# A change to a kernel

A Trainium2 kernel in raw Bass. Each change is traced through the code before it is run; then its result is given, and at the end why.

## The inputs

From the reference program:

~~~python
kernel_name = 'mk_early_fusion_d2_tok_img256_r4_4976a1'
~~~

The reference program's inputs, by name, type and shape:

~~~text
x: float32 [4, 64, 128, 64]
txt: float32 [4, 77, 64]
L0_tok_W: float32 [64, 1152]
L0_attn_pre_g: float32 [64]
L0_attn_pre_b: float32 [64]
L0_attn_post_g: float32 [64]
L0_attn_post_b: float32 [64]
L0_attn_norm_w: float32 [2, 64]
L0_attn_inproj_w: float32 [2, 512, 64]
L0_attn_conv_w: float32 [2, 256, 1, 4]
L0_attn_conv_b: float32 [2, 256]
L0_attn_xproj_w: float32 [2, 48, 256]
L0_attn_dtproj_w: float32 [2, 256, 16]
L0_attn_dtproj_b: float32 [2, 256]
L0_attn_A_log: float32 [2, 256, 16]
L0_attn_D_param: float32 [2, 256]
L0_attn_outproj_w: float32 [2, 64, 256]
L0_attn_normf_w: float32 [64]
L0_ffn_gamma: float32 [64]
L0_ffn_beta: float32 [64]
L0_ffn_Wr: float32 [64, 8]
L0_ffn_br: float32 [8]
L0_ffn_W1: float32 [8, 64, 128]
L0_ffn_b1: float32 [8, 128]
L0_ffn_W2: float32 [8, 128, 64]
L0_ffn_b2: float32 [8, 64]
L1_attn_A: float32 [64]
L1_attn_Bv: float32 [64]
L1_attn_C: float32 [64, 48]
L1_attn_M: float32 [48, 8, 1]
L1_attn_M_phi_plus: float32 [24, 64, 64]
L1_attn_M_phi_minus: float32 [24, 64, 64]
L1_ffn_router_w1: float32 [64, 32]
L1_ffn_router_b1: float32 [32]
L1_ffn_router_w2: float32 [32, 6]
L1_ffn_router_b2: float32 [6]
L1_ffn_expert_w1: float32 [6, 64, 64]
L1_ffn_expert_b1: float32 [6, 64]
L1_ffn_expert_w2: float32 [6, 64, 64]
L1_ffn_expert_b2: float32 [6, 64]
L1_ffn_expert_w3: float32 [6, 64, 64]
L1_ffn_expert_b3: float32 [6, 64]
~~~

## The kernel

This version passes the check below. Parts that the changes do not touch are left out, as marked.

~~~python
import concourse.bass as bass
import concourse.mybir as mybir
import numpy as np
from contextlib import ExitStack
BATCH, CH, TIME, VARS = 4, 64, 128, 64
TXT = 77
PATCH, STRIDE = 16, 8
NPATCH = (TIME + STRIDE - PATCH) // STRIDE + 1
FREQ = PATCH // 2 + 1
F = 64
TOK = VARS * NPATCH + TXT
CHK = 3
TC = TOK // CHK
PAIRCOLS = 2 * TOK
TILES = -(-PAIRCOLS // 128)
PADCOLS = TILES * 128
EPS = 1e-5
D, NS, R, KC = 256, 16, 16, 4
LAYERS = 2
SLOTS = BATCH * CHK
SW = TC + 4
E0, HID0 = 8, 128
SS, KF, KX = 64, 24, 8
CL = 8
NCH = -(-TOK // CL)
AW = CL - 1 + NCH * CL + 1
E1N, RH = 6, 32
XW = (TIME + STRIDE) // 2 * VARS
UW = 2 * TC
BIG = 1e30
SERIES_BELOW = 1.0 / 64
PD = 12
SKIP_AT = 7
POOL_GATE_AT = 5
PE_PIECE_AT, ACT_PIECE_AT, DVE_PIECE_AT = (1, 3, 5), (2, 4, 6, 8, 11), (7, 14, 18, 24, 26, 28)
V_PREG, V_PREB, V_POSTG, V_POSTB, V_NFW, V_G0, V_B0, V_RB1, V_A, V_BV = range(10)
M_CB, M_DTB, M_D, M_NW, M_A = 0, 2, 4, 6, 7
MCOLS = M_A + 2 * NS
W_U, W_G, W_X, W_DT, W_O, W_C = 0, 512, 768, 1024, 1280, 1664
W_SIZE = W_C + MCOLS + 1
V_EPS, V_EPS2 = 10, 11
V_SIZE = 12
C_SIZE = 416 + V_SIZE
E0_SIZE, E1_SIZE, ATT_SIZE = 2728, 3365, 400
def fusion_program(nc, t):
    fp32, bf16 = mybir.dt.float32, mybir.dt.bfloat16
    ALU, ACT, AX = mybir.AluOpType, mybir.ActivationFunctionType, mybir.AxisListType
    ds = bass.ds
    ctx = ExitStack()
    with ctx:
        def sb(name, shape, dt=fp32):
            return ctx.enter_context(nc.sbuf_tensor(name, shape, dt))
        def sem(name):
            return ctx.enter_context(nc.semaphore(name))
        H = sb("H", [128, PAIRCOLS])
        Z = sb("Z", [128, PADCOLS])
        big1 = sb("big1", [128, (2 * SLOTS + 1) * UW])
        X = big1[:, 0:BATCH * XW].rearrange("p (b m) -> p b m", b=BATCH)
        U = big1[:, 0:(SLOTS + 1) * UW]
        SG = big1[:, (SLOTS + 1) * UW:]
        QB = big1[:, 0:2 * F * SS].rearrange("p (s q e) -> p s q e", s=SS, q=2)
        ZS = big1[:, 2 * F * SS:(2 * F + NCH) * SS].rearrange("p (c s) -> p c s", s=SS)
        big2 = sb("big2", [128, NCH * 128])
        HB = big2[:, 0:2 * NS * TC].rearrange("p (j t) -> p j t", j=2 * NS)
        cut = [2 * NS * TC]
        def scan_buffer(n):
            cut[0] += n
            return big2[:, cut[0] - n:cut[0]]
# ... lines 69 to 72 left out
        bcs = [scan_buffer(184).bitcast(bf16)[:, 0:TC] for _ in range(2)]
        dt_ = [scan_buffer(UW) for _ in range(2)]
        dtu = [scan_buffer(UW), sb("dtu1", [128, UW])[:, :]]
        SH = big2[:, :].rearrange("p (b s c) -> p b s c", b=2, s=SS)
        ZT = big2[:, :].rearrange("p (b g m) -> p b g m", b=2, m=128)
        hn2 = sb("hn2", [128, max(SLOTS * SW, BATCH * AW)])
        LG = hn2[:, 0:AW * BATCH].rearrange("p (q b w) -> p q b w", q=2, b=2)
# ... lines 80 to 85 left out
        xdt = nb[:, 3 * TC:3 * TC + UW]
        spl = nb[:, 6 * TC:6 * TC + UW]
        res = nb[:, 5 * TC:6 * TC]
        prod[3], dbu[3] = nb[:, 2 * TC:3 * TC], nb[:, 8 * TC:9 * TC]
        cst = sb("cst", [128, C_SIZE])
        ident, center, mean = (cst[:, 128 * i:128 * i + 128] for i in range(3))
        selc, vec = cst[:, 384:416], cst[:, 416:416 + V_SIZE]
# ... lines 93 to 95 left out
        sel = sb("sel", [128, 32], bf16)
        mw = [sb(f"mw{l}", [128, W_SIZE]) for l in range(LAYERS)]
        psum = ctx.enter_context(nc.psum_tensor("psum", [128, 4096], fp32))
        e0 = big1[:, 0:E0_SIZE]
        w1z = big1[:, 0:2048].rearrange("p (e q h) -> p e q h", e=E0, q=2)
# ... lines 101 to 109 left out
        wtb = big2[:, 11008:11008 + PADCOLS // 2].bitcast(bf16)
# ... lines 111 to 131 left out
        def wu(l):
            return mw[l][:, W_U:W_U + 512].rearrange("p (k d) -> p k d", k=2)
        def wx(l):
            return mw[l][:, W_X:W_X + 256].rearrange("p (k m) -> p k m", k=2)
        def wo(l, half, par):
            at = W_O + 192 * half + 64 * (1 - par)
            return mw[l][:, at:at + 128]
        def bank(i, n=TC):
            return psum[:, 512 * i:512 * i + n]
        def col(l, i):
            return mw[l][:, W_C + i:W_C + i + 1]
# ... lines 143 to 153 left out
        a_exp, scaled, zsq, shifted, mats_ready, tap_step, sp_exp, sp_ln = (
            sem(n) for n in ("a_exp", "scaled", "zsq", "shifted", "mats_ready", "tap_step",
                             "sp_exp", "sp_ln"))
        spare = sem("spare")
        e0_loaded, e1_loaded, att_loaded = sem("e0_loaded"), sem("e1_loaded"), sem("att_loaded")
        logits, wtok_ready, wt_mm, wt_copied, wt_cast = (sem(n) for n in (
            "logits", "wtok_ready", "wt_mm", "wt_copied", "wt_cast"))
        wt_split, r_step, r_exp, wtok_zero = (sem(n) for n in (
            "wt_split", "r_step", "r_exp", "wtok_zero"))
        h1_ready, gelu_done, wrep, hs_done, e_out, h_e0 = (sem(n) for n in (
            "h1_ready", "gelu_done", "wrep", "hs_done", "e_out", "h_e0"))
# ... lines 165 to 176 left out
        T_SMALL = 1500
# ... lines 178 to 180 left out
        proj_ready, silu_done = sem("proj_ready"), sem("silu_done")
        outp_ready, z_updated = sem("outp_ready"), sem("z_updated")
        pre_mm, pre_act, bc_cast, pre_dve = sem("pre_mm"), sem("pre_act"), sem("bc_cast"), sem("pre_dve")
# ... lines 184 to 187 left out
        CR_SCAN, CR_DBU, CR_HC, CR_YACC, CR_CC, CR_YOUT = 4, 4, 4, 4, 2, 3
        SETUP = 16 * 6
# ... lines 190 to 209 left out
        def scan_pool(pool, l):
            with pool.Fori(0, 2) as bp:
                for si in range(6):
                    s = 6 * bp + si
                    S = 12 * l + s
# ... lines 215 to 230 left out
        def _(pool):
            nc.gpsimd.memset(hn2[:, :], 0.0).then_inc(zeroed, 1)
            nc.gpsimd.memset(Z[:, PAIRCOLS:], 0.0).then_inc(zeroed, 1)
            for l in range(LAYERS):
                scan_pool(pool, l)
            pool.wait_ge(z_updated, 15)
            nc.gpsimd.memset(wtok, 0.0).then_inc(wtok_zero, 1)
            nc.gpsimd.memset(hn2[:, 0:BATCH * AW], 0.0).then_inc(lg_zero, 1)
            pool.wait_ge(h_e0, 8)
            nc.gpsimd.memset(big1[:, 0:2 * F * SS], 0.0).then_inc(qb_zero, 1)
            pool.wait_ge(h_att, 22)
            nc.gpsimd.memset(wtok, 0.0).then_inc(wtok_zero, 1)
# ... lines 243 to 256 left out
        def rms_pe(pe, l):
            use = 1 + l
            with pe.Fori(0, 2) as bp:
# ... lines 260 to 264 left out
                for c in range(3):
                    pe.wait_ge(tap_step, 32 * l + 16 * bp + (4, 10, 16)[c])
                    for par in range(2):
                        slot = 6 * bp + 3 * par + c
                        for w in range(4):
                            i = 8 * c + 4 * par + w
                            pe.wait_ge(silu_done, 48 * l + 24 * bp + i + 1)
                            half, steps = w % 2, (2 if w < 2 else 1)
                            for k in range(steps):
                                wt = (wu(l)[:, k, 128 * half:128 * half + 128] if w < 2 else
                                      mw[l][:, W_G + 128 * half:W_G + 128 * half + 128])
                                last = nc.tensor.matmul(bank(6 + w % 2), wt,
                                                        hn2[:, ds(slot * SW + 3 - 2 * k, TC)],
                                                        start=(k == 0), stop=(k == steps - 1))
                            last.then_inc(proj_ready, 1)
        def pre_pe(pe, l, slot, piece):
            p = 13 * l + slot
            if piece == 0:
                pe.wait_ge(pre_act, 3 * p + 1)
                for k in range(2):
                    last = nc.tensor.matmul(bank(7), wx(l)[:, k, :],
                                            U[:, ds(slot * UW + k * TC, TC)],
                                            start=(k == 0), stop=(k == 1))
            else:
                pe.wait_ge(pre_act, 3 * p + piece + 1)
                if piece == 1:
                    pe.wait_ge(bc_cast, p + 1)
                last = nc.tensor.matmul(
                    bank(7), mw[l][:, W_DT + 128 * (piece - 1):W_DT + 128 * piece], ssmf,
                    start=True, stop=True)
            last.then_inc(pre_mm, 1)
        def rep_b(pe, l, s, n, q):
            S = 12 * l + s
            pe.wait_ge(dbu_done, 32 * S + 2 * n - 2 + CR_DBU)
            if n == 0 or n == NS:
                pe.wait_ge(pre_dve, PD * (13 * l + s + (n // NS)) + 4)
            q = (q + n // NS) % 2
            nc.tensor.matmul(bank(2 + n % 2), sel[:, n % NS:n % NS + 1].broadcast_to([128, 128]),
                             bcs[q], start=True, stop=True).then_inc(brep, 1)
        def rep_c(pe, l, s, n, q):
            pe.wait_ge(ccopied, 193 * l + 16 * s + n + CR_CC)
            q = (q + n // NS) % 2
            m = NS + n % NS
            nc.tensor.matmul(bank(4), sel[:, m:m + 1].broadcast_to([128, 128]),
                             bcs[q], start=True, stop=True).then_inc(crep, 1)
        def scan_pe(pe, l):
            pe.wait_ge(silu_done, 48 * (l + 1) + 2)
            for piece in range(3):
                pre_pe(pe, l, 0, piece)
            rep_b(pe, l, 0, 0, 0)
            rep_c(pe, l, 0, 0, 0)
            rep_b(pe, l, 0, 1, 0)
            with pe.Fori(0, 2) as bp:
                for si in range(6):
                    s, q = 6 * bp + si, si % 2
                    S = 12 * l + s
                    for n in range(NS):
                        rep_c(pe, l, s, n + 1, q)
                        rep_b(pe, l, s, n + 2, q)
                        if n in PE_PIECE_AT:
                            pre_pe(pe, l, s + 1, PE_PIECE_AT.index(n))
                        for half in range(2):
                            j = 2 * n + half
                            pe.wait_ge(hc_done, 32 * S + j + 1 + CR_HC)
                            if n == 0:
                                pe.wait_ge(y_out, 2 * S + half - 1 + CR_YOUT)
                            nc.tensor.matmul(bank(half), ident, prod[j % 4], start=(n == 0),
                                             stop=(n == NS - 1)).then_inc(y_acc, 1)
                            if n == SKIP_AT:
                                nc.tensor.matmul(bank(half), diag[:, half, :],
                                                 U[:, ds(s * UW + half * TC, TC)], start=False,
                                                 stop=False)
        def out_pe(pe, l):
            pe.wait_ge(gated, 13 * (l + 1) + 1)
            pe.wait_ge(da_ready, 388 * (l + 1))
            with pe.Fori(0, 2) as bp:
                for c in range(3):
                    pe.wait_ge(z_updated, 6 * l + 3 * bp + c - 2 + 3)
                    for i in range(4):
                        par, half = i // 2, i % 2
# ... lines 345 to 349 left out
        def spread_pe(pe, use):
            pe.wait_ge(wtok_ready, use + 1)
            for g in range(TILES):
                last = nc.tensor.matmul(psum[:, 512 + 128 * g:640 + 128 * g], wtok[:, g, :], ident,
                                        start=True, stop=True, skip_group_check=True)
            last.then_inc(wt_mm, 1)
        def experts0_pe(pe):
            pe.wait_ge(wt_split, 4)
            with pe.Fori(0, 3) as kk:
                for r in range(2):
# ... lines 360 to 362 left out
                    nc.tensor.matmul(bank(4 + r), b2bd, wtf[:, cols], start=True, stop=False,
                                     skip_group_check=True)
                    def down(u):
                        pe.wait_ge(hs_done, 16 * k + u + 1 + 4)
                        par = u % 2
                        nc.tensor.matmul(psum[64 * par:64 * par + 64,
                                              512 * (4 + r):512 * (4 + r) + TC],
                                         w2s[:, u // 2, :], hsc[u % 4], start=False, stop=u >= 14,
                                         skip_group_check=True).then_inc(e_out, 1)
                    for u in range(16):
                        e, par = u // 2, u % 2
                        pe.wait_ge(gelu_done, 16 * k + u - 1 + 2)
                        nc.tensor.matmul(bank(u % 2), w1z[:, e, par, :], Z[:, cols], start=True,
                                         stop=True).then_inc(h1_ready, 1)
                        pe.wait_ge(hs_done, 16 * k + u - 1 + 4)
                        i = 8 * par + e
                        nc.tensor.matmul(bank(2 + u % 2), sel[:, i:i + 1].broadcast_to([128, 128]),
                                         wtb[:, cols], start=True, stop=True).then_inc(wrep, 1)
                        if u >= 2:
                            down(u - 2)
                    down(14)
                    down(15)
        def experts1_pe(pe):
            pe.wait_ge(wt_split, 8)
            pe.wait_ge(sel2_ready, 1)
            with pe.Fori(0, 3) as kk:
                for r in range(2):
                    k = 2 * kk + r
                    cols = ds(k * TC, TC)
                    pe.wait_ge(h_e1, k + 1)
                    nc.tensor.matmul(bank(6 + r), b3bd, wtf[:, cols], start=True, stop=False)
                    def second(e):
                        pe.wait_ge(a1_done, 6 * k + e + 1 + 2)
                        pe.wait_ge(a2_done, 6 * k + e - 1 + 2)
                        nc.tensor.matmul(bank(2 + e % 2), w123[:, 1, e, :], hid[e % 2], start=True,
                                         stop=True).then_inc(l2_ready, 1)
                        pe.wait_ge(hs1_done, 6 * k + e - 1 + 2)
                        nc.tensor.matmul(bank(4 + e % 2), sel2[:, e, :], wtb[:, cols], start=True,
                                         stop=True).then_inc(wrep1, 1)
                    def third(e):
                        pe.wait_ge(hs1_done, 6 * k + e + 1 + 2)
                        nc.tensor.matmul(bank(6 + r), w123[:, 2, e, :], hsc[2 + e % 2], start=False,
                                         stop=e == E1N - 1).then_inc(e1_out, 1)
                    for e in range(E1N + 2):
                        if e < E1N:
                            pe.wait_ge(a1_done, 6 * k + e - 1 + 2)
                            nc.tensor.matmul(bank(e % 2), w123[:, 0, e, :], Z[:, cols], start=True,
                                             stop=True).then_inc(l1_ready, 1)
                        if 1 <= e <= E1N:
                            second(e - 1)
                        if e >= 2:
                            third(e - 2)
# ... lines 415 to 425 left out
            def q_group(g):
                if g >= 4:
                    pe.wait_ge(q_even, g - 3)
                    pe.wait_ge(q_odd, g - 3)
                for e in range(8):
                    for q in range(2):
                        at = 512 * (2 + g % 4) + SS * e
                        last = nc.tensor.matmul(psum[64 * q:64 * q + 64, at:at + SS],
                                                mv[:, 8 * g + e, :], ct, start=True, stop=True,
                                                skip_group_check=True)
                last.then_inc(q_mm, 1)
# ... lines 437 to 498 left out
            def token_outputs(bp):
                pe.wait_ge(zt_copied, 18 * (bp + 1))
                for g in range(NCH // 2):
                    at = 512 * (2 + 3 * bp) + 16 * g
                    last = nc.tensor.matmul(psum[:, at:at + 16], ZT[:, bp, g, :], apair,
                                            start=True, stop=True, skip_group_check=True)
                last.then_inc(f_out, 1)
# ... lines 506 to 591 left out
        def root_act(act, g, c, scale, bias):
            act.wait_ge(var_ready, g + c + 1)
            nc.scalar.activation(lnv[c], bank(3 + c), ACT.Ln, bias=col_eps(bias),
                                 scale=scale).then_inc(ln_done, 1)
            act.wait_ge(ln_done, g + c + 1)
            nc.scalar.activation(rstd[c], lnv[c], ACT.Exp, scale=-0.5).then_inc(rstd_ready, 1)
        def col_eps(v):
            return vec[:, V_EPS:V_EPS + 1] if v == EPS else vec[:, V_EPS2:V_EPS2 + 1]
        def norm_act(act, cn, rn, scale, bias):
            with act.Fori(0, 2) as bp:
                for c in range(3):
                    act.wait_ge(centered, 6 * cn + 3 * bp + c + 1)
                    nc.scalar.activation(sq[c], bank(c), ACT.Square).then_inc(squared, 1)
                for c in range(3):
                    root_act(act, 6 * rn + 3 * bp, c, scale, bias)
        def rms_act(act, l):
            use = 1 + l
            with act.Fori(0, 2) as bp:
# ... lines 610 to 612 left out
                for c in range(3):
                    for par in range(2):
                        slot = 6 * bp + 3 * par + c
                        for w in range(4):
                            i = 8 * c + 4 * par + w
                            half = w % 2
                            act.wait_ge(proj_ready, 48 * l + 24 * bp + i + 1)
                            dst = (U if w < 2 else SG)[:, ds(slot * UW + half * TC, TC)]
                            if w < 2:
                                nc.scalar.activation(dst, bank(6 + w % 2), ACT.Silu,
                                                     bias=col(l, M_CB + half)).then_inc(silu_done, 1)
                            else:
                                nc.scalar.activation(dst, bank(6 + w % 2),
                                                     ACT.Silu).then_inc(silu_done, 1)
                nc.scalar.preload_act_table_set("natural_log_exp_and_others")
        def pre_act_piece(act, l, slot, q, piece):
            p = 13 * l + slot
            if piece == 0:
                act.wait_ge(pre_mm, 3 * p + 1)
                nc.scalar.activation(ssmf, bank(7), ACT.Identity).then_inc(pre_act, 1)
                nc.scalar.activation(bcs[q], bank(7), ACT.Identity).then_inc(bc_cast, 1)
            elif piece < 3:
                act.wait_ge(pre_mm, 3 * p + piece + 1)
                half = piece - 1
                nc.scalar.activation(xdt[:, half * TC:(half + 1) * TC], bank(7), ACT.Identity,
                                     bias=col(l, M_DTB + half)).then_inc(pre_act, 1)
            elif piece == 3:
                act.wait_ge(pre_dve, PD * p + 5)
                nc.scalar.activation(spl, spl, ACT.Exp).then_inc(sp_exp, 1)
            else:
                act.wait_ge(pre_dve, PD * p + 9)
                nc.scalar.activation(spl, spl, ACT.Ln, bias=1.0).then_inc(sp_ln, 1)
        def decay(act, l, s, j, q):
            S = 12 * l + s
            n, half = j // 2, j % 2
            act.wait_ge(scanned, 32 * S + 2 * l + j - 1 + CR_SCAN)
            nc.scalar.activation(bank(5 + j % 2), dt_[q][:, half * TC:(half + 1) * TC], ACT.Exp,
                                 scale=col(l, M_A + half * NS + n)).then_inc(da_ready, 1)
        def copy_c(act, l, s, n):
            act.wait_ge(crep, 193 * l + 16 * s + n + 1)
            act.wait_ge(hc_done, 32 * (12 * l + s) + 2 * n - 2 + CR_HC)
            nc.scalar.activation(csb[n % 2], bank(4), ACT.Identity).then_inc(ccopied, 1)
        def scan_act(act, l):
            for piece in range(5):
                pre_act_piece(act, l, 0, 0, piece)
            act.wait_ge(pre_dve, PD * 13 * l + 11)
            for j in range(4):
                decay(act, l, 0, j, 0)
                if j == 1:
                    copy_c(act, l, 0, 0)
            with act.Fori(0, 2) as bp:
                for si in range(6):
                    s, q = 6 * bp + si, si % 2
                    S = 12 * l + s
                    for n in range(1, NS):
                        if n > 1:
                            decay(act, l, s, 2 * n, q)
                        copy_c(act, l, s, n)
                        if n > 1:
                            decay(act, l, s, 2 * n + 1, q)
                        if n in ACT_PIECE_AT:
                            pre_act_piece(act, l, s + 1, 1 - q, ACT_PIECE_AT.index(n))
                    act.wait_ge(pre_dve, PD * (13 * l + s + 1) + 11)
                    for j in range(2):
                        decay(act, l, s + 1, j, 1 - q)
                    copy_c(act, l, s + 1, 0)
                    for half in range(2):
                        act.wait_ge(y_acc, 32 * S + 31 + half + CR_YACC)
                        act.wait_ge(gated, 13 * l + s + 2)
                        nc.scalar.activation(y1[:, half * TC:(half + 1) * TC], bank(half),
                                             ACT.Identity).then_inc(y_out, 1)
                        decay(act, l, s + 1, 2 + half, 1 - q)
        def top2_act(act, use):
            act.wait_ge(r_step, t["r_top"][use])
            d = rt[:, T_SMALL + 36 * 4:T_SMALL + 36 * 5]
            nc.scalar.activation(d, d, ACT.Exp).then_inc(r_exp, 1)
        def spread_act(act, use):
            act.wait_ge(wt_mm, use + 1)
            nc.scalar.activation(wtf, psum[:, 512:512 + PADCOLS], ACT.Identity).then_inc(
                wt_copied, 1)
            nc.scalar.activation(wtb, psum[:, 512:512 + PADCOLS], ACT.Identity).then_inc(wt_cast, 1)
        def filter_act(act):
            act.wait_ge(qb_zero, 1)
            def q_even_group(g):
                act.wait_ge(q_mm, g + 1)
                nc.scalar.activation(QB[0:64, :, 0, 8 * g:8 * g + 8], psum[
                    0:64, 512 * (2 + g % 4):512 * (3 + g % 4)].rearrange("p (e s) -> p s e", e=8),
                    ACT.Identity).then_inc(q_even, 1)
            for g in range(8):
                q_even_group(g)
# ... lines 703 to 824 left out
        def rms_dve(dve, l, then):
# ... lines 826 to 835 left out
            with dve.Fori(0, 2) as bp:
# ... lines 837 to 841 left out
                for c in range(3):
                    dve.wait_ge(rstd_ready, g + c + 1)
                    for par in range(2):
# ... lines 845 to 847 left out
                        if c > 0:
                            dve.wait_ge(tap_step, at)
                            nc.vector.tensor_copy(
                                hn2[:, ds(slot * SW + 1, 3)],
                                hn2[:, ds((slot - 1) * SW + TC + 1, 3)]).then_inc(tap_step, 1)
                            dve.wait_ge(tap_step, at + 1)
                        for tap in range(2):
                            nc.vector.tensor_tensor(
# ... lines 856 to 858 left out
        def pre_dve_piece(dve, l, slot, q, piece):
            p = 13 * l + slot
            b = bcs[q]
            lo, hi = slice(64, 128), slice(96, 128)
            if piece == 0:
                dve.wait_ge(bc_cast, p + 1)
                dve.wait_ge(pre_act, 3 * p + 2)
                nc.vector.tensor_tensor(res[lo], ssmf[lo], b[lo], ALU.subtract).then_inc(pre_dve, 1)
                dve.wait_ge(pre_dve, PD * p + 1)
                nc.vector.tensor_copy(b[lo], res[lo]).then_inc(pre_dve, 1)
                dve.wait_ge(pre_dve, PD * p + 2)
                nc.vector.tensor_tensor(res[hi], res[hi], b[hi], ALU.subtract).then_inc(pre_dve, 1)
                dve.wait_ge(pre_dve, PD * p + 3)
                nc.vector.tensor_copy(b[hi], res[hi]).then_inc(pre_dve, 1)
            elif piece == 1:
                dve.wait_ge(pre_act, 3 * p + 4)
                nc.vector.tensor_scalar(spl, xdt, 40.0, None, ALU.min).then_inc(pre_dve, 1)
            elif piece == 2:
                dve.wait_ge(sp_exp, p + 1)
                tmp = dtu[q]
                nc.vector.tensor_scalar(tmp, spl, 1.0 / 3.0, -0.5, ALU.mult,
                                        ALU.add).then_inc(pre_dve, 1)
                dve.wait_ge(pre_dve, PD * p + 6)
                nc.vector.tensor_tensor(tmp, tmp, spl, ALU.mult).then_inc(pre_dve, 1)
                dve.wait_ge(pre_dve, PD * p + 7)
                nc.vector.scalar_tensor_tensor(dt_[q], tmp, 1.0, spl, ALU.add,
                                               ALU.mult).then_inc(pre_dve, 1)
                dve.wait_ge(pre_dve, PD * p + 8)
                nc.vector.tensor_scalar(tmp, spl, SERIES_BELOW, None, ALU.is_ge).then_inc(pre_dve, 1)
            elif piece == 3:
                dve.wait_ge(sp_ln, p + 1)
                nc.vector.tensor_tensor(spl, spl, xdt, ALU.max).then_inc(pre_dve, 1)
            elif piece == 4:
                nc.vector.copy_predicated(dt_[q], dtu[q].bitcast(mybir.dt.int32),
                                          spl).then_inc(pre_dve, 1)
            else:
                dve.wait_ge(pre_dve, PD * p + 11)
                nc.vector.tensor_tensor(dtu[q], dt_[q], U[:, ds(slot * UW, UW)],
                                        ALU.mult).then_inc(pre_dve, 1)
        def drive(dve, l, s, j, q):
            S = 12 * l + s
            n, half = j // 2, j % 2
            dve.wait_ge(brep, 194 * l + 16 * s + n + 1)
            dve.wait_ge(scanned, 32 * S + 2 * l + j - 3 + CR_SCAN)
            if j == 0:
                dve.wait_ge(pre_dve, PD * (13 * l + s) + 12)
            nc.vector.tensor_tensor(dbu[j % 4],
                                    dtu[q][:, half * TC:(half + 1) * TC], bank(2 + n % 2),
                                    ALU.mult).then_inc(dbu_done, 1)
        def scan_dve(dve, l):
            dve.wait_ge(silu_done, 48 * (l + 1) + 2)
            for piece in range(6):
                if piece == 4:
                    dve.wait_ge(pre_dve, PD * 13 * l + 10)
                    nc.vector.memset(ringc[:, 31:32], 0.0).then_inc(spare, 1)
                pre_dve_piece(dve, l, 0, 0, piece)
            with dve.Fori(0, 2) as bp:
                for si in range(6):
                    s, q, first = 6 * bp + si, si % 2, si % 3 == 0
                    S = 12 * l + s
                    drive(dve, l, s, 0, q)
                    for j in range(2 * NS):
                        if j == DVE_PIECE_AT[4]:
                            dve.wait_ge(pre_dve, PD * (13 * l + s + 1) + 10)
                        if j + 1 < 2 * NS:
                            drive(dve, l, s, j + 1, q)
                        dve.wait_ge(da_ready, 388 * l + 32 * s + j + 1)
                        dve.wait_ge(dbu_done, 32 * S + j + 1 + CR_DBU)
                        nc.vector.tensor_tensor_scan(
                            HB[:, j, :], bank(5 + j % 2), dbu[j % 4],
                            0.0 if first else HB[:, j, TC - 1:TC], ALU.mult,
                            ALU.add).then_inc(scanned, 1)
                        if j in DVE_PIECE_AT:
                            pre_dve_piece(dve, l, s + 1, 1 - q, DVE_PIECE_AT.index(j))
            dve.wait_ge(da_ready, 388 * l + 386)
            nc.vector.memset(ringc[:, 30:31], 0.0).then_inc(scanned, 2)
        def out_dve(dve, l):
            with dve.Fori(0, 2) as bp:
                for c in range(3):
                    dve.wait_ge(outp_ready, 6 * l + 3 * bp + c + 1)
                    z = Z[:, ds(bp * TOK + c * TC, TC)]
                    nc.vector.tensor_tensor(z, z, bank(c), ALU.add).then_inc(z_updated, 1)
        r_count = [0]
        def route_dve(dve, use, n, br, idx):
            G = 2 * TILES
            def then(ins):
                r_count[0] += 1
                ins.then_inc(r_step, 1)
                dve.wait_ge(r_step, r_count[0])
            def wide(i):
                return rt[:, 288 * i:288 * i + G * n].rearrange("p (g e) -> p g e", e=n)
            def small(i):
                return rt[:, T_SMALL + 36 * i:T_SMALL + 36 * i + 36]
            def spread(v):
                return v.unsqueeze(2).broadcast_to([128, G, n])
# ... lines 954 to 965 left out
            def first(src, m, oh):
                then(nc.vector.tensor_reduce(small(m), src, AX.X, ALU.max))
                then(nc.vector.tensor_tensor(eq, src, spread(small(m)), ALU.is_equal))
                then(nc.vector.tensor_tensor(eq, eq, row(idx), ALU.mult))
                then(nc.vector.tensor_reduce(small(3), eq, AX.X, ALU.max))
                then(nc.vector.tensor_tensor(oh, eq, spread(small(3)), ALU.is_equal))
# ... lines 972 to 1000 left out
            def then(ins):
                n[0] += 1
                ins.then_inc(a_step, 1)
                dve.wait_ge(a_step, n[0])
# ... lines 1005 to 1020 left out
        def filter_dve(dve):
# ... lines 1022 to 1057 left out
            for i in range(CL):
                n = NCH if i < TOK - CL * (NCH - 1) else NCH - 1
                dve.wait_ge(taps_mm, i + 1)
                for bp in range(2):
                    at = bp * TOK + i
                    h = H[:, at:at + CL * (n - 1) + 1:CL]
                    nc.vector.tensor_tensor(h, h, psum[:, 512 * (4 + i % 2) + NCH * bp:
                                                       512 * (4 + i % 2) + NCH * bp + n],
                                            ALU.add).then_inc(h_att, 1)
            for bp in range(2):
                for g in range(18):
# ... lines 1069 to 1074 left out
                for c in range(3):
                    n = min(512, TOK - 512 * c)
                    h = H[:, bp * TOK + 512 * c:bp * TOK + 512 * c + n]
                    nc.vector.tensor_tensor(h, h, bank(2 + 3 * bp + c, n),
                                            ALU.add).then_inc(h_att, 1)
        @block.vector
        def _(dve):
            steps = [0]
            def then(ins):
                steps[0] += 1
                ins.then_inc(dve_step, 1)
                dve.wait_ge(dve_step, steps[0])
            for i, (ring, count) in enumerate(((scanned, CR_SCAN), (dbu_done, CR_DBU),
                                               (hc_done, CR_HC), (y_acc, CR_YACC),
                                               (ccopied, CR_CC), (y_out, CR_YOUT), (normed, 3),
                                               (silu_done, 2), (z_updated, 3), (pre_act, 1),
                                               (gated, 1), (gelu_done, 2), (hs_done, 4),
                                               (e_out, 4), (h_e0, 2), (a1_done, 2), (a2_done, 2),
                                               (l2_ready, 2), (hs1_done, 2), (e1_out, 2),
# ... lines 1094 to 1147 left out
            with dve.Fori(0, 3) as kk:
                for r in range(2):
# ... lines 1150 to 1157 left out
                    h = H[:, ds(k * TC, TC)]
                    nc.vector.tensor_tensor(h, h, bank(6 + r), ALU.add).then_inc(h_e1, 1)
def _layout(i):
    a = {k: np.asarray(v) for k, v in i.items()}
# ... lines 1162 to 1174 left out
    cst = np.zeros((128, C_SIZE), f4)
# ... lines 1176 to 1182 left out
                 (V_B0, "L0_ffn_beta")):
        cst[:, 416 + v] = dup(a[n])
    cst[:, 416 + V_EPS], cst[:, 416 + V_EPS2] = EPS, EPS * EPS
    d["cst"] = cst
    d["txt"] = a["txt"].reshape(2, 2, TXT, F).transpose(1, 3, 0, 2).reshape(128, 2 * TXT)
    inp = np.zeros((128, 2048), f4)
    for l in range(LAYERS):
# ... lines 1190 to 1215 left out
        rows = slice(64 * q, 64 * q + 64)
# ... lines 1217 to 1229 left out
        rows = slice(64 * q, 64 * q + 64)
# ... lines 1231 to 1256 left out
def kernel(**inputs):
# ... lines 1258 to 1262 left out
    t = {k: nc.dram_tensor("in_" + k, v.shape, _mybir.dt.float32, kind="ExternalInput").ap()
         for k, v in arrays.items()}
    t["out"] = nc.dram_tensor("out_h", (128, PAIRCOLS), _mybir.dt.float32,
# ... lines 1266 to 1271 left out
~~~

## The check

Each version is built for the chip and then run in the instruction-level simulator with its race detector on. The run must end, and the outputs must be finite and agree with the reference within bounds. A version can fail by a data race, a semaphore race, a deadlock, NaN or inf, wrong values, a read of memory that it has not written, or a refusal by the build. The simulator fills memory that was never written with NaN and refuses most reads of bytes that still belong to an earlier tile. The race detector takes semaphore waits and drains, with what follows from them, as order. Queue order serves between TensorE's matmuls and transposes, except in the row-tile case below; on another engine it does not order a compute instruction's write after an earlier compute instruction's read, whatever the distance. It also counts as data races, when nothing orders them, two engines on one PSUM bank and 32-partition quadrant, reads included; two matmuls from different row tiles of one tiling mode into one bank and quadrant; and two Pool instructions in which different Q7 cores both read or both write the same 16 partitions, the cores being counted from each operand's start partition. A wait on an engine's compute instruction covers its earlier compute instructions. Most reads of SBUF or PSUM bytes last written under another tensor's name are refused, padding included.

## Change 1, to the kernel above

~~~diff
--- before.py
+++ after.py
@@ -28,18 +28,21 @@
 XW = (TIME + STRIDE) // 2 * VARS
 UW = 2 * TC
 BIG = 1e30
+LEAD = 3.0 ** (-1 / 3)
 SERIES_BELOW = 1.0 / 64
-PD = 12
+PD = 7
 SKIP_AT = 7
 POOL_GATE_AT = 5
-PE_PIECE_AT, ACT_PIECE_AT, DVE_PIECE_AT = (1, 3, 5), (2, 4, 6, 8, 11), (7, 14, 18, 24, 26, 28)
+PE_PIECE_AT = (0, 2, 4)
+ACT_PIECE_AT = (1, 2, 4, 6, 5, 9, 5, 7, 8, 10, 11, 12, 13, 14)
+DVE_PIECE_AT = (8, 15, 22, 23, 28, 29, 30)
 V_PREG, V_PREB, V_POSTG, V_POSTB, V_NFW, V_G0, V_B0, V_RB1, V_A, V_BV = range(10)
 M_CB, M_DTB, M_D, M_NW, M_A = 0, 2, 4, 6, 7
 MCOLS = M_A + 2 * NS
 W_U, W_G, W_X, W_DT, W_O, W_C = 0, 512, 768, 1024, 1280, 1664
 W_SIZE = W_C + MCOLS + 1
-V_EPS, V_EPS2 = 10, 11
-V_SIZE = 12
+V_EPS, V_EPS2, V_LNA, V_CUT = 10, 11, 12, 13
+V_SIZE = 14
 C_SIZE = 416 + V_SIZE
 E0_SIZE, E1_SIZE, ATT_SIZE = 2728, 3365, 400
 def fusion_program(nc, t):
@@ -154,6 +157,7 @@
         a_exp, scaled, zsq, shifted, mats_ready, tap_step, sp_exp, sp_ln = (
             sem(n) for n in ("a_exp", "scaled", "zsq", "shifted", "mats_ready", "tap_step",
                              "sp_exp", "sp_ln"))
+        sp_abs = sem("sp_abs")
         spare = sem("spare")
         e0_loaded, e1_loaded, att_loaded = sem("e0_loaded"), sem("e1_loaded"), sem("att_loaded")
         logits, wtok_ready, wt_mm, wt_copied, wt_cast = (sem(n) for n in (
@@ -269,11 +273,12 @@
                         for w in range(4):
                             i = 8 * c + 4 * par + w
                             pe.wait_ge(silu_done, 48 * l + 24 * bp + i + 1)
+                            at = bank((0, 1, 6, 7)[w])
                             half, steps = w % 2, (2 if w < 2 else 1)
                             for k in range(steps):
                                 wt = (wu(l)[:, k, 128 * half:128 * half + 128] if w < 2 else
                                       mw[l][:, W_G + 128 * half:W_G + 128 * half + 128])
-                                last = nc.tensor.matmul(bank(6 + w % 2), wt,
+                                last = nc.tensor.matmul(at, wt,
                                                         hn2[:, ds(slot * SW + 3 - 2 * k, TC)],
                                                         start=(k == 0), stop=(k == steps - 1))
                             last.then_inc(proj_ready, 1)
@@ -288,7 +293,7 @@
             else:
                 pe.wait_ge(pre_act, 3 * p + piece + 1)
                 if piece == 1:
-                    pe.wait_ge(bc_cast, p + 1)
+                    pe.wait_ge(bc_cast, 3 * p + 1)
                 last = nc.tensor.matmul(
                     bank(7), mw[l][:, W_DT + 128 * (piece - 1):W_DT + 128 * piece], ssmf,
                     start=True, stop=True)
@@ -297,7 +302,7 @@
             S = 12 * l + s
             pe.wait_ge(dbu_done, 32 * S + 2 * n - 2 + CR_DBU)
             if n == 0 or n == NS:
-                pe.wait_ge(pre_dve, PD * (13 * l + s + (n // NS)) + 4)
+                pe.wait_ge(bc_cast, 3 * (13 * l + s + (n // NS)) + 3)
             q = (q + n // NS) % 2
             nc.tensor.matmul(bank(2 + n % 2), sel[:, n % NS:n % NS + 1].broadcast_to([128, 128]),
                              bcs[q], start=True, stop=True).then_inc(brep, 1)
@@ -308,7 +313,7 @@
             nc.tensor.matmul(bank(4), sel[:, m:m + 1].broadcast_to([128, 128]),
                              bcs[q], start=True, stop=True).then_inc(crep, 1)
         def scan_pe(pe, l):
-            pe.wait_ge(silu_done, 48 * (l + 1) + 2)
+            pe.wait_ge(silu_done, 48 * (l + 1) + 4)
             for piece in range(3):
                 pre_pe(pe, l, 0, piece)
             rep_b(pe, l, 0, 0, 0)
@@ -369,17 +374,20 @@
                                               512 * (4 + r):512 * (4 + r) + TC],
                                          w2s[:, u // 2, :], hsc[u % 4], start=False, stop=u >= 14,
                                          skip_group_check=True).then_inc(e_out, 1)
-                    for u in range(16):
-                        e, par = u // 2, u % 2
-                        pe.wait_ge(gelu_done, 16 * k + u - 1 + 2)
-                        nc.tensor.matmul(bank(u % 2), w1z[:, e, par, :], Z[:, cols], start=True,
-                                         stop=True).then_inc(h1_ready, 1)
-                        pe.wait_ge(hs_done, 16 * k + u - 1 + 4)
-                        i = 8 * par + e
-                        nc.tensor.matmul(bank(2 + u % 2), sel[:, i:i + 1].broadcast_to([128, 128]),
-                                         wtb[:, cols], start=True, stop=True).then_inc(wrep, 1)
-                        if u >= 2:
-                            down(u - 2)
+                    for e in range(E0):
+                        for par in range(2):
+                            u = 2 * e + par
+                            pe.wait_ge(gelu_done, 16 * k + u - 1 + 2)
+                            nc.tensor.matmul(bank(u % 2), w1z[:, e, par, :], Z[:, cols], start=True,
+                                             stop=True).then_inc(h1_ready, 1)
+                            pe.wait_ge(hs_done, 16 * k + u - 1 + 4)
+                            i = 8 * par + e
+                            nc.tensor.matmul(bank(2 + u % 2),
+                                             sel[:, i:i + 1].broadcast_to([128, 128]),
+                                             wtb[:, cols], start=True, stop=True).then_inc(wrep, 1)
+                        if e >= 1:
+                            down(2 * e - 2)
+                            down(2 * e - 1)
                     down(14)
                     down(15)
         def experts1_pe(pe):
@@ -619,29 +627,44 @@
                             act.wait_ge(proj_ready, 48 * l + 24 * bp + i + 1)
                             dst = (U if w < 2 else SG)[:, ds(slot * UW + half * TC, TC)]
                             if w < 2:
-                                nc.scalar.activation(dst, bank(6 + w % 2), ACT.Silu,
+                                nc.scalar.activation(dst, bank((0, 1, 6, 7)[w]), ACT.Silu,
                                                      bias=col(l, M_CB + half)).then_inc(silu_done, 1)
                             else:
-                                nc.scalar.activation(dst, bank(6 + w % 2),
+                                nc.scalar.activation(dst, bank((0, 1, 6, 7)[w]),
                                                      ACT.Silu).then_inc(silu_done, 1)
                 nc.scalar.preload_act_table_set("natural_log_exp_and_others")
         def pre_act_piece(act, l, slot, q, piece):
             p = 13 * l + slot
+            half = piece % 2
+            cols = slice(half * TC, (half + 1) * TC)
             if piece == 0:
                 act.wait_ge(pre_mm, 3 * p + 1)
                 nc.scalar.activation(ssmf, bank(7), ACT.Identity).then_inc(pre_act, 1)
+            elif piece == 1:
                 nc.scalar.activation(bcs[q], bank(7), ACT.Identity).then_inc(bc_cast, 1)
-            elif piece < 3:
-                act.wait_ge(pre_mm, 3 * p + piece + 1)
-                half = piece - 1
-                nc.scalar.activation(xdt[:, half * TC:(half + 1) * TC], bank(7), ACT.Identity,
+            elif piece < 4:
+                act.wait_ge(pre_mm, 3 * p + piece)
+                nc.scalar.activation(xdt[:, cols], bank(7), ACT.Identity,
                                      bias=col(l, M_DTB + half)).then_inc(pre_act, 1)
-            elif piece == 3:
-                act.wait_ge(pre_dve, PD * p + 5)
-                nc.scalar.activation(spl, spl, ACT.Exp).then_inc(sp_exp, 1)
+            elif piece < 6:
+                rows = (slice(64, 128), slice(96, 128))[half]
+                act.wait_ge(pre_dve, PD * p + half + 1)
+                nc.scalar.activation(bcs[q][rows], res[rows], ACT.Identity).then_inc(bc_cast, 1)
+            elif piece < 8:
+                act.wait_ge(pre_act, 3 * p + half + 3)
+                nc.scalar.activation(spl[:, cols], xdt[:, cols], ACT.Abs).then_inc(sp_abs, 1)
+            elif piece < 10:
+                act.wait_ge(sp_abs, 2 * p + half + 1)
+                nc.scalar.activation(spl[:, cols], spl[:, cols], ACT.Exp, scale=-1.0,
+                                     bias=vec[:, V_LNA:V_LNA + 1]).then_inc(sp_exp, 1)
+            elif piece < 12:
+                act.wait_ge(sp_exp, 2 * p + half + 1)
+                nc.scalar.activation(dtu[q][:, cols], spl[:, cols], ACT.Relu,
+                                     bias=vec[:, V_CUT:V_CUT + 1])
             else:
-                act.wait_ge(pre_dve, PD * p + 9)
-                nc.scalar.activation(spl, spl, ACT.Ln, bias=1.0).then_inc(sp_ln, 1)
+                act.wait_ge(pre_dve, PD * p + 4)
+                nc.scalar.activation(spl[:, cols], spl[:, cols], ACT.Ln, bias=1.0,
+                                     scale=1.0 / LEAD).then_inc(sp_ln, 1)
         def decay(act, l, s, j, q):
             S = 12 * l + s
             n, half = j // 2, j % 2
@@ -653,9 +676,9 @@
             act.wait_ge(hc_done, 32 * (12 * l + s) + 2 * n - 2 + CR_HC)
             nc.scalar.activation(csb[n % 2], bank(4), ACT.Identity).then_inc(ccopied, 1)
         def scan_act(act, l):
-            for piece in range(5):
+            for piece in (0, 1, 2, 3, 4, 5, 6, 7, 8, 9, 10, 11, 12, 13):
                 pre_act_piece(act, l, 0, 0, piece)
-            act.wait_ge(pre_dve, PD * 13 * l + 11)
+            act.wait_ge(pre_dve, PD * 13 * l + 6)
             for j in range(4):
                 decay(act, l, 0, j, 0)
                 if j == 1:
@@ -670,9 +693,10 @@
                         copy_c(act, l, s, n)
                         if n > 1:
                             decay(act, l, s, 2 * n + 1, q)
-                        if n in ACT_PIECE_AT:
-                            pre_act_piece(act, l, s + 1, 1 - q, ACT_PIECE_AT.index(n))
-                    act.wait_ge(pre_dve, PD * (13 * l + s + 1) + 11)
+                        for piece, at in enumerate(ACT_PIECE_AT):
+                            if at == n:
+                                pre_act_piece(act, l, s + 1, 1 - q, piece)
+                    act.wait_ge(pre_dve, PD * (13 * l + s + 1) + 6)
                     for j in range(2):
                         decay(act, l, s + 1, j, 1 - q)
                     copy_c(act, l, s + 1, 0)
@@ -861,38 +885,29 @@
             b = bcs[q]
             lo, hi = slice(64, 128), slice(96, 128)
             if piece == 0:
-                dve.wait_ge(bc_cast, p + 1)
+                dve.wait_ge(bc_cast, 3 * p + 1)
                 dve.wait_ge(pre_act, 3 * p + 2)
                 nc.vector.tensor_tensor(res[lo], ssmf[lo], b[lo], ALU.subtract).then_inc(pre_dve, 1)
-                dve.wait_ge(pre_dve, PD * p + 1)
-                nc.vector.tensor_copy(b[lo], res[lo]).then_inc(pre_dve, 1)
-                dve.wait_ge(pre_dve, PD * p + 2)
+            elif piece == 1:
+                dve.wait_ge(bc_cast, 3 * p + 2)
                 nc.vector.tensor_tensor(res[hi], res[hi], b[hi], ALU.subtract).then_inc(pre_dve, 1)
+            elif piece == 2:
+                dve.wait_ge(sp_exp, 2 * p + 2)
+                nc.vector.scalar_tensor_tensor(dt_[q], spl, -0.5 / LEAD ** 2, spl, ALU.add,
+                                               ALU.mult).then_inc(pre_dve, 1)
+            elif piece == 3:
                 dve.wait_ge(pre_dve, PD * p + 3)
-                nc.vector.tensor_copy(b[hi], res[hi]).then_inc(pre_dve, 1)
-            elif piece == 1:
-                dve.wait_ge(pre_act, 3 * p + 4)
-                nc.vector.tensor_scalar(spl, xdt, 40.0, None, ALU.min).then_inc(pre_dve, 1)
-            elif piece == 2:
-                dve.wait_ge(sp_exp, p + 1)
-                tmp = dtu[q]
-                nc.vector.tensor_scalar(tmp, spl, 1.0 / 3.0, -0.5, ALU.mult,
-                                        ALU.add).then_inc(pre_dve, 1)
-                dve.wait_ge(pre_dve, PD * p + 6)
-                nc.vector.tensor_tensor(tmp, tmp, spl, ALU.mult).then_inc(pre_dve, 1)
-                dve.wait_ge(pre_dve, PD * p + 7)
-                nc.vector.scalar_tensor_tensor(dt_[q], tmp, 1.0, spl, ALU.add,
+                nc.vector.scalar_tensor_tensor(dt_[q], dt_[q], 1.0 / LEAD, spl, ALU.add,
                                                ALU.mult).then_inc(pre_dve, 1)
-                dve.wait_ge(pre_dve, PD * p + 8)
-                nc.vector.tensor_scalar(tmp, spl, SERIES_BELOW, None, ALU.is_ge).then_inc(pre_dve, 1)
-            elif piece == 3:
-                dve.wait_ge(sp_ln, p + 1)
-                nc.vector.tensor_tensor(spl, spl, xdt, ALU.max).then_inc(pre_dve, 1)
             elif piece == 4:
                 nc.vector.copy_predicated(dt_[q], dtu[q].bitcast(mybir.dt.int32),
                                           spl).then_inc(pre_dve, 1)
+            elif piece == 5:
+                dve.wait_ge(pre_dve, PD * p + 5)
+                nc.vector.scalar_tensor_tensor(dt_[q], xdt, 0.0, dt_[q], ALU.max,
+                                               ALU.add).then_inc(pre_dve, 1)
             else:
-                dve.wait_ge(pre_dve, PD * p + 11)
+                dve.wait_ge(pre_dve, PD * p + 6)
                 nc.vector.tensor_tensor(dtu[q], dt_[q], U[:, ds(slot * UW, UW)],
                                         ALU.mult).then_inc(pre_dve, 1)
         def drive(dve, l, s, j, q):
@@ -901,15 +916,15 @@
             dve.wait_ge(brep, 194 * l + 16 * s + n + 1)
             dve.wait_ge(scanned, 32 * S + 2 * l + j - 3 + CR_SCAN)
             if j == 0:
-                dve.wait_ge(pre_dve, PD * (13 * l + s) + 12)
+                dve.wait_ge(pre_dve, PD * (13 * l + s) + 7)
             nc.vector.tensor_tensor(dbu[j % 4],
                                     dtu[q][:, half * TC:(half + 1) * TC], bank(2 + n % 2),
                                     ALU.mult).then_inc(dbu_done, 1)
         def scan_dve(dve, l):
-            dve.wait_ge(silu_done, 48 * (l + 1) + 2)
-            for piece in range(6):
+            dve.wait_ge(silu_done, 48 * (l + 1) + 4)
+            for piece in range(7):
                 if piece == 4:
-                    dve.wait_ge(pre_dve, PD * 13 * l + 10)
+                    dve.wait_ge(sp_ln, 2 * (13 * l) + 2)
                     nc.vector.memset(ringc[:, 31:32], 0.0).then_inc(spare, 1)
                 pre_dve_piece(dve, l, 0, 0, piece)
             with dve.Fori(0, 2) as bp:
@@ -919,7 +934,7 @@
                     drive(dve, l, s, 0, q)
                     for j in range(2 * NS):
                         if j == DVE_PIECE_AT[4]:
-                            dve.wait_ge(pre_dve, PD * (13 * l + s + 1) + 10)
+                            dve.wait_ge(sp_ln, 2 * (13 * l + s + 2))
                         if j + 1 < 2 * NS:
                             drive(dve, l, s, j + 1, q)
                         dve.wait_ge(da_ready, 388 * l + 32 * s + j + 1)
@@ -1087,7 +1102,7 @@
             for i, (ring, count) in enumerate(((scanned, CR_SCAN), (dbu_done, CR_DBU),
                                                (hc_done, CR_HC), (y_acc, CR_YACC),
                                                (ccopied, CR_CC), (y_out, CR_YOUT), (normed, 3),
-                                               (silu_done, 2), (z_updated, 3), (pre_act, 1),
+                                               (silu_done, 4), (z_updated, 3), (pre_act, 1),
                                                (gated, 1), (gelu_done, 2), (hs_done, 4),
                                                (e_out, 4), (h_e0, 2), (a1_done, 2), (a2_done, 2),
                                                (l2_ready, 2), (hs1_done, 2), (e1_out, 2),
@@ -1183,6 +1198,7 @@
                  (V_B0, "L0_ffn_beta")):
         cst[:, 416 + v] = dup(a[n])
     cst[:, 416 + V_EPS], cst[:, 416 + V_EPS2] = EPS, EPS * EPS
+    cst[:, 416 + V_LNA], cst[:, 416 + V_CUT] = np.log(LEAD), -LEAD * SERIES_BELOW
     d["cst"] = cst
     d["txt"] = a["txt"].reshape(2, 2, TXT, F).transpose(1, 3, 0, 2).reshape(128, 2 * TXT)
     inp = np.zeros((128, 2048), f4)
~~~

### Trace

1. Hunks in order.
 - Constants: `LEAD`; `PD` 12→7; new piece schedules for PE (3 pieces), ACT (14) and DVE (7); two more `vec` columns, `V_LNA` and `V_CUT`; `V_SIZE` 14.
 - New semaphore `sp_abs`.
 - `rms_pe`: projections go to banks 0, 1, 6, 7 instead of 6, 7.
 - `pre_pe` and `rep_b`: `bc_cast` now counts three per slot. `scan_pe`: `silu_done` offset 4.
 - `experts0_pe`: `down` is issued in pairs.
 - `rms_act`: reads the same four banks.
 - `pre_act_piece`: 14 pieces over `ssmf`, `bcs`, `xdt`, `spl`, `dtu`, `res`. `scan_act`: prologue and loop follow it.
 - `pre_dve_piece`, `drive`, `scan_dve`: 7 increments of `pre_dve`, waits on `sp_ln` in twos.
 - Credit of `silu_done` 2→4. `cst` gets ln(LEAD) and -LEAD/64.

2. Arithmetic. ACT leaves t = LEAD·e in `spl`, with e = exp(-|x|). DVE forms (t - 0.5/LEAD²)·t, then (that + 1/LEAD)·t = t³ - 0.5e² + e. LEAD³ = 1/3, so this is e - e²/2 + e³/3. `scale=1.0 / LEAD, bias=1.0` gives ln(1+e). The mask Relu(t - LEAD/64) has nonzero bits exactly where e > 1/64. Piece 5 adds max(x, 0). The result is softplus, so values close. The two new constants lie in `cst`, filled by `_layout` and covered by `C_SIZE`.

3. Projection banks. Credit 4 and `wait_ge(silu_done, 48l+24bp+i+1)` require i-3 completed Silus, so projection i waits for Silu i-4, the same w and the same bank. i=0 passes on credit; i=4 needs Silu 0; i=23 needs Silu 19. Banks 0 and 1 were last read by `out_dve` or the norm; the preceding `tap_step` wait is on later DVE work. At the scan start all 48(l+1)+4 are awaited. Part of `rms_pe` and `rms_act` is left out; the printed part closes.

4. Expert pairing. At e=1, u=2 and 3 need hs 0 and 1, then `down(0)` and `down(1)` run. At e=2, u=5 needs hs 3, which depends on no missing `down`, since four `hsc` buffers exist. The last pair is 14 and 15. No cycle is visible; the consumer is left out.

5. Counts per slot p. `pre_act` has credit 1; ACT pieces 0, 2, 3 bring it to 3p+2, 3p+3, 3p+4. PE piece 1 waits 3p+2 and `bc_cast` 3p+1 before overwriting bank 7; piece 2 waits 3p+3. ACT piece 2 waits `pre_mm` 3p+2, piece 3 waits 3p+3. `bc_cast` rises at pieces 1, 4 and 5; `rep_b` waits for 3p+3. `pre_dve` rises at DVE pieces 0 to 6, giving 7p+1 to 7p+7. `drive` waits +7 and ACT's decays wait +6, when `dt_` is final. All agree.

6. Deadlock in the steady loop? ACT piece 4 (n=5) needs DVE piece 0 (j=8), with decays to 11 already issued. ACT piece 5 (n=9) needs j=15. DVE piece 2 (j=22) needs `sp_exp` from n=8 and n=10. ACT piece 12 (n=13) needs DVE piece 3 (j=23). DVE stops before j=28 for both `sp_ln`; ACT piece 13 at n=14 follows decay 29, which needs scan 27, already issued. PE at n=0, 2, 4 likewise precedes its ACT readers. No cycle.

7. Other buffers. `bcs` rows 64–127 are rewritten by ACT after `pre_dve` 7p+1, and DVE's update of `res[hi]` waits for `bc_cast` 3p+2, so that read is finished. `xdt` is last read by DVE piece 5, and ACT waits 7p+6 before the next slot. `dtu[q]` is written by Relu without an increment, yet the later `sp_ln` increments cover it for `copy_predicated`. Piece 6 waits 7p+6, after the mask read.

8. The new same-engine hazard is `spl` on ACT. Pieces 10 and 11 read it: `nc.scalar.activation(dtu[q][:, cols], spl[:, cols], ACT.Relu, ...)`. Pieces 12 and 13 overwrite it: `nc.scalar.activation(spl[:, cols], spl[:, cols], ACT.Ln, ...)`. Is each Ln write ordered after the Relu read of the same half? By the check, ACT queue order does not order a write after an earlier read.

9. Steady loop. Relu half 0 runs at n=11 after decay 23. At n=13, decay 26 waits `scanned` for scan 24, and scan 24 waited `da_ready` for decay 24, issued after that Relu. So piece 12 is ordered. Relu half 1 at n=12 follows decay 25; at n=14 decay 28 waits scan 26, hence decay 26, issued after it. Both halves close through the scan chain.

10. Prologue, l=0, p=0. `for piece in (0, 1, ..., 13)` runs with no decay between. Piece 10 waits `sp_exp` 1 and reads `spl` half 0. Piece 11 waits `sp_exp` 2 and reads half 1. Piece 12 waits `pre_dve` 4, then writes half 0. `pre_dve` 4 comes from DVE piece 3, which waits `pre_dve` 3, from piece 2, which waits `sp_exp` 2. That last increment belongs to the Exp of piece 9, before either Relu. The Relus increment nothing and no later ACT instruction is awaited.

11. Does another wait close it? DVE could finish pieces 2 and 3 from `sp_exp` 2 alone, whatever the Relus do. `sp_abs` and `pre_act` were satisfied earlier. Piece 13 writes half 1 with the same satisfied `pre_dve` 4; it does not wait on piece 12's `sp_ln`. Thus Relu half 0 against Ln half 0, and Relu half 1 against Ln half 1, are read-then-write pairs with nothing the detector accepts between them. The Trainium skill's "PSUM — Partial Sum Buffer" calls ScalarE's queue strict FIFO, but its "ScalarE: Activation LUTs" page has back-to-back ACTIVATEs overlapping by about 93 ns, so FIFO issue is no completion wait; the check's rule decides.

12. Weighing. Algebra, counts, banks and the schedule hold in the printed lines. The prologue hazard exists on every schedule of layer 0 and recurs in layer 1, and nothing earlier is seen to fail. Forecast: a data race on `spl` between an ACT Relu read and an ACT Ln write in the first scan's prologue.

Verdict before the run: it fails with a data race (chance of passing: 14 in 100).

### Result

The version passed the check.

## Why change 1 passed

A near version deadlocked:

~~~text
DeadlockException: Deadlock detected!
simulate(): machine quiescent with 10 timeline(s) still parked — deadlock:
  Core 0: DVE waits for an instruction of its own.
  The program has branches, so an instruction said to be still to come may never run.
  Core 0: DVE is stuck at I-14633 (TensorTensor, kernel.py:920): pre_dve (Sem188) is 13 and must be >= 14. DVE I-14384 (TensorTensor, kernel.py:890) adds 1 on each pass of its loop, and DVE is stuck in that loop at I-14633; 78 more instructions would add to it.
[cut]
~~~

From that version to this one:

~~~diff
--- before.py
+++ after.py
@@ -34,7 +34,7 @@
 SKIP_AT = 7
 POOL_GATE_AT = 5
-PE_PIECE_AT = (0, 3, 5)
-ACT_PIECE_AT = (2, 3, 5, 7, 4, 8, 6, 8, 9, 10, 11, 12, 13, 14)
-DVE_PIECE_AT = (7, 13, 22, 23, 29, 30, 30)
+PE_PIECE_AT = (0, 2, 4)
+ACT_PIECE_AT = (1, 2, 4, 6, 5, 9, 5, 7, 8, 10, 11, 12, 13, 14)
+DVE_PIECE_AT = (8, 15, 22, 23, 28, 29, 30)
 V_PREG, V_PREB, V_POSTG, V_POSTB, V_NFW, V_G0, V_B0, V_RB1, V_A, V_BV = range(10)
 M_CB, M_DTB, M_D, M_NW, M_A = 0, 2, 4, 6, 7
~~~

The easiest place to break is how DVE selects pieces: `if j in DVE_PIECE_AT` followed by `DVE_PIECE_AT.index(j)`. `index` returns only the first match, so every entry must be distinct. `DVE_PIECE_AT = (8, 15, 22, 23, 28, 29, 30)` is, so all seven pieces run and each slot adds `PD = 7` to `pre_dve`. ACT may repeat 5, because `enumerate(ACT_PIECE_AT)` issues both pieces 4 and 6 there.

The near version had `(7, 13, 22, 23, 29, 30, 30)`. At j = 30 it ran piece 5 only and never piece 6. The prologue gave 7 and the first loop slot 6, hence 13. For s = 1 in layer 0, `drive` waits for 7·1 + 7 = 14. The message names that value and shows DVE stuck on its own semaphore. This rule comes from the code and is confirmed by the message.

The new order is also feasible: ACT pieces 8 and 9 (n = 8, 10) precede DVE piece 2 (j = 22), and piece 13 (n = 14) needs scan 27 and DVE piece 3 (j = 23), both issued before the DVE wait at j = 28.

Why the detector accepts the prologue's Relu read and later Ln write of `spl` is not pinned by any printed line.

The trace in hindsight. Steps 10 to 12 went wrong as a forecast: "nothing the detector accepts between them", then "exists on every schedule". The stated queue rule was taken as sufficient for a report. The run reported none. `pre_dve` 4 does descend only from `sp_exp` 2, before piece 11, so the printed waits give no explicit edge, and nothing printed shows why the checker passed it. The pass conflicts with that reading of the rule; it does not settle the chip's order. The skill's strict FIFO and overlapping ACTIVATEs do not settle it either.

Step 6 found no cycle but never tested the selection by `.index(j)`. Quoting `DVE_PIECE_AT.index(DVE_PIECE_AT[k])` for all seven entries would have shown the fragile requirement of that selection, distinctness, and that it holds. The counts in steps 5 and 6 recount correctly. The trace named no other fault than the `spl` pair, and that pair stands in this passing version.

To carry over. When pieces are placed by `tuple.index(j)`, check that the entries are distinct and that the increments per slot equal the constant in the waits. Treat a same-engine read-then-write pair without a wait as a possible race, not a certain report.
